# A change to a kernel

A Trainium2 kernel in Tile. Each change is traced through the code before it is run; then its result is given, and at the end why.

## The inputs

From the reference program:

~~~python
kernel_name = 'mk_cond_seq_d1_seqx_r2_a43de0'
~~~

The reference program's inputs, by name, type and shape:

~~~text
x: float32 [16, 512, 512]
cond_1024: float32 [16, 512]
mask_BxSxSx11_ik0: int32 [16, 512, 512, 11]
L0_cond_W_self: float32 [512, 1024]
L0_cond_b_self: float32 [512]
L0_cond_w_bias: float32 [11]
L0_cond_b_bias: float32 []
L0_cond_Wq: float32 [2, 512, 512]
L0_cond_bq: float32 [2, 512]
L0_cond_Wk: float32 [2, 512, 512]
L0_cond_bk: float32 [2, 512]
L0_cond_Wout: float32 [2, 16, 32, 512]
L0_cond_bout: float32 [2, 512]
~~~

## The kernel

This version passes the check below. Parts that the changes do not touch are left out, as marked.

~~~python
from contextlib import ExitStack
import concourse.bass as bass
import concourse.tile as tile
from concourse import mybir
from concourse._compat import with_exitstack
F32 = mybir.dt.float32
I32 = mybir.dt.int32
AF = mybir.ActivationFunctionType
ALU = mybir.AluOpType
AX = mybir.AxisListType
P = 128
NEG = -9000000000000000.0
@with_exitstack
def gat_kernel(
    ctx: ExitStack,
    tc: tile.TileContext,
    xT,
    xn,
    xkvT,
    qT,
    adj,
    wsT,
# ... lines 23 to 33 left out
):
    nc = tc.nc
    B, F, N = xT.shape
    NG, L = adj.shape[3], adj.shape[4]
    H, DH = 16, 32
    C = F // P
    HL = P // DH
    NT = N // P
    BM = B * NG
    S = 2 * NG
    W = H * S
    ND = NG - 1
    WD = H * 2 * ND
    R = P // HL
    HN = (N - NG) // 2
    SCALE = float(1.0 / DH**0.5)
    PSUM = bass.MemoryType.PSUM
    DRAM = bass.MemoryType.DRAM
    const = ctx.enter_context(tc.tile_pool(name="const", bufs=1))
    dram = ctx.enter_context(tc.tile_pool(name="dram", bufs=1, space=DRAM))
    load = ctx.enter_context(tc.tile_pool(name="load", bufs=2))
    sfp = ctx.enter_context(tc.tile_pool(name="sfp", bufs=3))
    msk = ctx.enter_context(tc.tile_pool(name="msk", bufs=2))
    ps_s = ctx.enter_context(tc.tile_pool(name="ps_s", bufs=2, space=PSUM))
    acc = {}
    def bank(name, at=None):
        tag = {} if at is None else {"bufs": 1}
        return acc["pool"].tile([P, 512], F32, tag="acc" if at is None else f"acc{at}", name=name, **tag)
    ctx.enter_context(tc.manual_schedule())
    ws_v = const.tile([P, C, F], F32, name="ws_v")
    ws_s = const.tile([P, 4, 2, F // 2], F32, name="ws_s")
    qw = const.tile([P, C, B], F32, name="qw")
    bo = const.tile([P, C], F32, name="bo")
    wb_sb = const.tile([P, L], F32, name="wb_sb")
    bb_sb = const.tile([P, 1], F32, name="bb_sb")
    kvn = const.tile([P, C, BM], F32, name="kvn")
    g0 = const.tile([P, C, WD], F32, name="g0")
    zero = const.tile([P, HL * 2 * DH], F32, name="zero")
    cq_d = dram.tile([B, H, 2, NG], F32, name="cq_d")
    EARLY = 5
    parts_of = ((0, EARLY), (EARLY, B))
    vw_d = [dram.tile([2, C, (hi - lo) * NG, P], F32, name=f"vw_d{lo}") for lo, hi in parts_of]
    bd_d = [dram.tile([C, hi - lo, 32, HL, 2, DH], F32, name=f"bd_d{lo}") for lo, hi in parts_of]
    g_d = dram.tile([C * C, P, B - 2, WD // C], F32, name="g_d")
    g1_d = dram.tile([C * C, P, WD // C], F32, name="g1_d")
    nz_d = dram.tile([B, N], F32, name="nz_d")
    xs, xns, rss, adjs, nzs, sfs, cqs, gs, vds = {}, {}, {}, {}, {}, {}, {}, {}, {}
    adds, fulls, wts, outs, held, conds, prods = {}, {}, {}, [], [None] * 3, {}, {}
    sums, parts, done, cleared = {}, {}, {}, []
    def behind(one, other):
        if other is not None:
            info = mybir.DependencyInfo(mybir.DependencyClass.Sync, mybir.DependencyReason.DATA)
            tc.add_manual_dep(one.ins, other.ins.name, info, reason="loads in turn")
    def load_x(b, ks=range(C), ins=None):
        if ks[0] == 0:
            xs[b] = load.tile([P, C, N], F32, tag="x", name=f"x{b}", bufs=3)
        at = slice(ks[0], ks[-1] + 1)
        behind(nc.sync.dma_start(xs[b][:, at], xT[b].rearrange("(c p) n -> p c n", p=P)[:, at]), ins)
    def load_xn(b, h, ins=None, js=slice(0, 2)):
        if js.start == 0:
            xns[b, h] = load.tile([P, 2, F], F32, tag="xn", name=f"xn{b}_{h}")
        rows = xn[b].rearrange("(p h j) f -> p h j f", h=2, j=2)[:, h]
        behind(nc.sync.dma_start(xns[b, h][:, js], rows[:, js]), ins)
    def load_adj(b, h, ins=None, ts=slice(0, 2)):
        if ts.start == 0:
            adjs[b, h] = load.tile([P, 2, S * L], I32, tag="adj", name=f"adj{b}_{h}", bufs=3)
        a = adj[b, h * 2 * P : (h + 1) * 2 * P].rearrange("(t p) d m l -> p t (d m l)", p=P)
        behind(nc.sync.dma_start(adjs[b, h][:, ts], a[:, ts]), ins)
    def load_cq(b, ins=None):
        cqs[b] = load.tile([P, HL, S], F32, tag="cq", name=f"cq{b}")
        for a in range(HL):
            behind(nc.sync.dma_start(
                cqs[b][bass.ts(a, R)].rearrange("p h m -> p (h m)"),
                cq_d[b : b + 1, bass.ts(a, HL)].rearrange("b h d m -> b (h d m)").partition_broadcast(R),
            ), ins if a == 0 else None)
    def load_keys(b, ks=range(C), ins=None):
        if ks[0] == 0:
            gs[b] = gp.tile([P, C, WD], F32, tag="g", name=f"g{b}")
        src = g1_d if b == 1 else g_d[:, :, b - 2]
        at = slice(C * ks[0], C * (ks[-1] + 1))
        to = gs[b].rearrange("p c (a w) -> p (c a) w", a=C)[:, at]
        behind(nc.sync.dma_start(to, src.rearrange("x p w -> p x w")[:, at]), ins)
    def load_values(b, ins=None):
        vds[b] = gp.tile([P, HL, 2, DH], F32, tag="vd", name=f"vd{b}", bufs=1)
        for c in range(C):
            behind(nc.sync.dma_start(
                vds[b][bass.ts(c, 32)].rearrange("p e i g -> p (e i g)"), bd_d[b >= EARLY][c, b if b < EARLY else b - EARLY].rearrange("r e i g -> r (e i g)")
            ), ins if c == 0 else None)
    def clear_first():
        n = C * EARLY * 32 // P
        nc.gpsimd.dma_start(
            bd_d[0].rearrange("c b r e i g -> (c b r) (e i g)").rearrange("(n p) w -> p n w", p=P),
            zero.unsqueeze(1).to_broadcast([P, n, HL * 2 * DH]),
        )
    def clear_rest(n, ins):
        rows = (B - EARLY) * 8
        to = bd_d[1][n // 2].rearrange("b r e i g -> (b r) (e i g)").rearrange("(n p) w -> p n w", p=rows)
        behind(nc.sync.dma_start(
            to[:, n % 2 * 2 : n % 2 * 2 + 2], zero[:rows].unsqueeze(1).to_broadcast([rows, 2, HL * 2 * DH])
        ), ins)
    def blocks(n):
        found = []
        bb = bd_d[n].rearrange("c b r e i g -> (c b) r e i g")
        vv = vw_d[n].rearrange("d c (b m) (e g) -> d (c b) m e g", m=NG, e=HL)
        for e in range(HL):
            for i in range(2):
                j = (e * S) // 32 + i
                for d in range(2):
                    lo = max(e * S + d * NG, 32 * j)
                    hi = min(e * S + (d + 1) * NG, 32 * j + 32)
                    if lo < hi:
                        m, r = lo - e * S - d * NG, lo - 32 * j
                        found.append((bb[:, r : r + hi - lo, e, i], vv[d, :, m : m + hi - lo, e]))
        return found
    def clears(b):
        at = cleared.count(b)
        cleared.append(b)
        if b < 3 and (b, at) != (0, 0):
            clear_rest(3 * b - 1 + at, done["exp" if at == 1 else "xsum"])
    def spill(n, queue=nc.sync):
        for _ in range(n):
            queue.dma_start(*copies.pop(0))
    def row_sum(b, j):
        if j == 0:
            rss[b] = msk.tile([P, 4], F32, tag="rs", name=f"rs{b}")
        t = xns[b, j // 2]
        nc.scalar.activation(t[:, j % 2], t[:, j % 2], AF.Identity, accum_out=rss[b][:, j : j + 1])
    def row_mask(b, queue=nc.sync):
        t = msk.tile([P, 4], F32, tag="nz4", name=f"nz4_{b}")
        nc.gpsimd.tensor_scalar(t, rss[b], 0.0, 0.0, ALU.is_equal, ALU.is_equal)
        queue.dma_start(nz_d[b].rearrange("(p j) -> p j", j=4), t)
    def load_nz(b, ins=None):
        nzs[b] = load.tile([P, N], F32, tag="nz", name=f"nz{b}")
        behind(nc.sync.dma_start(nzs[b], nz_d[b : b + 1].partition_broadcast(P)), ins)
    def row_sums(b):
        t = rss[b] = load.tile([P, 2, F], F32, tag="xn", name=f"rx{b}")[:, 0]
        nc.gpsimd.tensor_add(t, xs[b][:, 0], xs[b][:, 1])
        for k in range(2, C):
            nc.gpsimd.tensor_add(t, t, xs[b][:, k])
    def row_flags(b):
        ps = bank(f"ps_nz{b}")
        for a in range(HL):
            nc.tensor.matmul(ps[bass.ts(a, R), :N], ones[:, :R], rss[b], start=True, stop=True)
        nzs[b] = load.tile([P, N], F32, tag="nz", name=f"nz{b}")
        nc.vector.tensor_scalar(nzs[b], ps[:, :N], 0.0, None, ALU.not_equal)
    def weight_sums():
        (a11, a12), (a21, a22) = [[ws_v[:, 2 * j : 2 * j + 2, bass.ts(i, F // 2)] for j in range(2)] for i in range(2)]
        s1, s2, s3, s4 = (ws_s[:, i] for i in range(4))
        nc.gpsimd.tensor_add(s1, a21, a22)
        nc.gpsimd.tensor_sub(s2, s1, a11)
        nc.gpsimd.tensor_sub(s3, a11, a21)
        nc.gpsimd.tensor_sub(s4, a12, s2)
    def half(l):
        return slice(NG + l * HN, NG + (l + 1) * HN)
    def x_block(b, j, l):
        return xs[b][:, 2 * j : 2 * j + 2, half(l)]
    def x_sum(b, n):
        if b > 0:
            t = xsum.tile([P, 2, HN], F32, tag=f"t{n}", name=f"t{b}_{n}")
        else:
            if n == 1:
                held[0] = sfp.tile([P, C, N], F32, tag="sf", name="t0")
            t = held[0][:, n - 1, : 2 * HN].rearrange("p (k n) -> p k n", k=2)
        sums[b, n] = t
        one, two = {
            1: lambda: (x_block(b, 0, 1), x_block(b, 0, 0)),
            2: lambda: (x_block(b, 1, 1), sums[b, 1]),
            3: lambda: (x_block(b, 1, 1), x_block(b, 0, 1)),
            4: lambda: (x_block(b, 1, 0), sums[b, 2]),
        }[n]()
        done["xsum"] = nc.gpsimd.tensor_sub(t, one, two)
    def product(b, n):
# ... lines 206 to 221 left out
        for i in range(2):
            for k in range(2):
                for a in range(HL):
# ... lines 225 to 233 left out
                    else:
                        to = parts[b, "a"][i][bass.ts(a, R), :HN]
                        start, stop = (n, k) == (1, 0), (n, k) == (4, 1)
                    nc.tensor.matmul(to, lhs, x[:, k], start=start, stop=stop, skip_group_check=n != 2)
    def partial(b, f, l):
        to = block(b, f, l)
        for i in range(2):
            done["partial"] = nc.vector.scalar_tensor_tensor(
                to[:, i], nzs[b][:, half(l)], qw[:, 2 * f + i, b : b + 1], parts[b, "a"][i][:, :HN],
                ALU.mult, ALU.add,
            )
    def block(b, f, l):
        return sfs[b][:, 2 * f : 2 * f + 2, half(l)]
    def joined(b, key, f, l):
        done["joined"] = nc.vector.tensor_add(
            block(b, f, l), parts[b, key][:, : 2 * HN].rearrange("p (i n) -> p i n", i=2), block(b, f, l)
        )
    def new_self(b):
        sfs[b] = sfp.tile([P, C, N], F32, tag="sf", name=f"sf{b}")
        nc.scalar.copy(sfs[b][:, :, :NG], kvn[:, :, bass.ts(b, NG)])
    def mask_mul(b, h):
        a = adjs[b, h].rearrange("p t (m l) -> p (t m) l", l=L)
        p = prods[b, h] = (msk if h == 0 or b == 0 else xsum).tile(
            [P, 2 * S, L + 1], F32, tag="prod", name=f"prod{b}_{h}", bufs=1
        )
        if b == 0:
            nc.scalar.copy(p[:, :, :L], a)
            nc.gpsimd.tensor_mul(p[:, :, :L], p[:, :, :L], wb_sb.unsqueeze(1).to_broadcast([P, 2 * S, L]))
        else:
            for l in range(L):
                nc.scalar.activation(p[:, :, l], a[:, :, l], AF.Identity, scale=wb_sb[:, l : l + 1])
    def mask_count(b, h):
        a = adjs[b, h]
        cond = msk.tile([P, 2 * S], F32, tag="cond", name=f"cond{b}_{h}")
        nc.vector.tensor_reduce(cond, a.rearrange("p t (m l) -> p (t m) l", l=L), AX.X, ALU.add)
        nc.gpsimd.tensor_scalar(prods[b, h][:, :, L], cond, 0.0, NEG, ALU.is_le, ALU.mult)
    def mask_sum(b, h):
        add = conds[b, h] = msk.tile([P, 2 * S], F32, tag="add", name=f"add{b}_{h}")
        done["masks"] = nc.vector.tensor_reduce(add, prods.pop((b, h)), AX.X, ALU.add)
        adds[b, h] = msk.tile([P, 2, HL, S], F32, tag="both", name=f"both{b}_{h}")
    def mask_spread(b, h, quarters=range(4)):
        add = conds[b, h]
        for a in quarters:
            for g in range(HL):
                r = bass.ts(g, R)
                done["spread"] = nc.scalar.copy(adds[b, h][bass.ts(a, R), :, g], add[r].rearrange("p (t m) -> p t m", t=2))
    def full_add(b, nt):
        f = fulls[b, nt] = msk.tile([P, H * S], F32, tag="full", name=f"full{b}_{nt}").rearrange(
            "p (g h m) -> p g h m", g=HL, m=S
        )
        shape = [P, HL, HL, S]
        done["full"] = nc.gpsimd.tensor_add(
            f, cqs[b].unsqueeze(1).to_broadcast(shape),
            adds[b, nt // 2][:, nt % 2].unsqueeze(2).to_broadcast(shape),
        )
    def scores(b, nt, g, bank, ks=range(C), onto=None):
        keys = gs[b].rearrange("p c (a w) -> p c a w", a=HL)
        whole = len(ks) == C and onto is None
        if onto is not None:
            nc.tensor.matmul(
                bank[:, : H * NG], onto, fulls[b, nt][:, bass.ts(g, 2)].rearrange("p g h m -> p (g h m)"),
                start=True, stop=False, skip_group_check=True,
            )
        for j in range(2):
            for k in ks:
                for a in range(HL):
                    to, of = bank[bass.ts(a, R), bass.ts(j, WD // HL)], keys[:, k, a]
                    if onto is not None:
                        to = bank[bass.ts(a, R), bass.ts(j, H * NG // 2)].rearrange("p (h m) -> p h m", m=NG)[:, :, 1:]
                        of = of.rearrange("p (h m) -> p h m", m=ND)
                    nc.tensor.matmul(
                        to, sfs[b][:, k, bass.ds(nt * P + (2 * g + j) * R, R)], of,
                        start=(onto is None and k == 0 and (whole or j == 0)), stop=(k == C - 1 and (whole or j == 1)),
                        skip_group_check=onto is not None,
                    )
    def softmax_view(f):
        return f.rearrange("p (a g) h (d m) -> p a (g h d) m", a=2, m=NG)
    full = [P, 2, H, NG]
    def weigh(b, nt, ps, between=None):
        f = softmax_view(fulls.pop((b, nt)))
        done["mixed"] = nc.vector.tensor_add(
            f[:, :, :, 1:], ps[:, :, : WD // 2].rearrange("p g (h m) -> p g h m", m=ND), f[:, :, :, 1:]
        )
        mx = ps[:, 0, WD // 2 : WD // 2 + 2 * H].rearrange("p (g h) -> p g h", g=2)
        nc.vector.tensor_reduce(mx, f, AX.X, ALU.max)
        if between is not None:
            between()
        s = soft.tile(full, F32, tag="s", name=f"s{b}_{nt}", bufs=3)
        done["weigh"] = nc.vector.tensor_sub(s, f, mx.unsqueeze(3).to_broadcast(full))
        return s
    def expo(s):
        sw = s.rearrange("p a h m -> p (a h m)")
        done["exp"] = nc.scalar.activation(sw, sw, AF.Exp)
    def weigh_half(b, nt, bank, s, a):
        f = bank[:, : H * NG].rearrange("p (h m) -> p h m", m=NG)
        mx = soft.tile([P, H], F32, tag="mxh", name=f"mx{b}_{nt}{a}")
        nc.vector.tensor_reduce(mx, f, AX.X, ALU.max)
        nc.vector.tensor_sub(s[:, a], f, mx.unsqueeze(2).to_broadcast([P, H, NG]))
        nc.scalar.activation(s[:, a], s[:, a], AF.Exp)
    def normal_half(b, nt, s, a, engine):
        sm = soft.tile([P, H], F32, tag="smh", name=f"sm{b}_{nt}{a}")
        nc.vector.tensor_reduce(sm, s[:, a], AX.X, ALU.add)
        nc.vector.reciprocal(sm, sm)
        done["half"] = engine.tensor_mul(s[:, a], s[:, a], sm.unsqueeze(2).to_broadcast([P, H, NG]))
    def turn_half(b, nt, s, a):
        nc.vector.transpose(
            wts[b][:, nt, bass.ts(a, W // 2)], s[:, a].rearrange("p h m -> p (h m)")
        )
    def normal(b, nt, s):
        sm = soft.tile([P, 2, H], F32, tag="sm", name=f"sm{b}_{nt}")
        nc.vector.tensor_reduce(sm, s, AX.X, ALU.add)
        done["sum"] = nc.vector.reciprocal(sm, sm)
        done["normal"] = nc.gpsimd.tensor_mul(s, s, sm.unsqueeze(3).to_broadcast(full))
    def turn(b, nt, s):
        if nt == 0:
            wts[b] = work.tile([P, NT, W], F32, tag="wt", name=f"wt{b}")
        nc.vector.transpose(wts[b][:, nt], s.rearrange("p a h m -> p (a h m)"))
    def attend(b, banks, tiles=slice(0, NT), start=True, stop=True):
        wt = wts[b][:, tiles].rearrange("p t (g w) -> p (t g) w", g=HL)
        vd = vds[b].rearrange("p e i g -> p (e i g)")
        for i in range(2):
            for e in range(HL):
                for a in range(HL):
                    r = bass.ts(a, R)
                    nc.tensor.matmul(
                        banks[a][bass.ts(e, DH)].rearrange("p (t n) -> p t n", n=32),
                        vd[r, bass.ts(2 * e + i, DH)], wt[r, :, bass.ts(e * S // 32 + i, 32)],
                        start=start and i == 0, stop=stop and i == 1,
                    )
    def finish(b, o, banks):
        for c in range(C):
            done["add", c] = nc.vector.tensor_add(o[:, c], banks[c], sfs[b][:, c])
        for c in range(C):
            nc.scalar.activation(o[:, c], o[:, c], AF.Relu, bias=bo[:, c : c + 1])
    def residual(b, c, o):
        nc.gpsimd.tensor_add(o[:, c], o[:, c], xs[b][:, c])
        outs.append((b, c, o))
    def store():
        for b, c, o in outs:
            nc.sync.dma_start(out[b, bass.ts(c, P)], o[:, c])
        outs.clear()
    late = ctx.enter_context(tc.tile_pool(name="late", bufs=1))
    with tc.tile_pool(name="setup", bufs=1) as sp, tc.tile_pool(name="ps_acc", bufs=4, space=PSUM) as acc["pool"]:
        wq_sb = sp.tile([P, 2, C, F], F32, name="wq_sb")
        wo_sb = sp.tile([P, 2, C, F], F32, name="wo_sb")
        khD = sp.tile([P, 2 * C, B * ND], F32, name="khD")
        kvT = sp.tile([P, C, BM], F32, name="kvT")
        q_sb = sp.tile([P, C, B], F32, name="q_sb")
        sel = sp.tile([P, B], F32, name="sel")
        bs_sb = sp.tile([P, C], F32, name="bs_sb")
        bk_sb = sp.tile([P, 2, C], F32, name="bk_sb")
        bq_sb = sp.tile([P, 2, C], F32, name="bq_sb")
        bo_sb = sp.tile([P, 2, C], F32, name="bo_sb")
        bqw = sp.tile([P, 2, C], F32, name="bqw")
        bqbd = sp.tile([P, 2, C, DH], F32, name="bqbd")
        ones = sp.tile([P, P], F32, name="ones")
        br_sb = sp.tile([P, F], F32, name="br_sb")
        ws_q = load.tile([P, C, F], F32, tag="x", name="ws_q", bufs=3)
        wk_sb = [sfp.tile([P, C, F], F32, tag="sf", name=f"wk{d}") for d in range(2)]
        kvD = sfp.tile([P, C, N], F32, tag="sf", name="kvD")[:, :, : B * ND]
        with tc.tile_pool(name="setup_k", bufs=1) as sk:
            xkv = sk.tile([P, C, BM], F32, name="xkv")
            nzk = sk.tile([P, BM], F32, name="nzk")
            rsk = sk.tile([P, BM], F32, name="rsk")
            nc.vector.memset(ones, 1.0)
            ps_q = ps_s.tile([P, 2, 512], F32, tag="s", name="ps_q4")
# ... lines 400 to 409 left out
            for _ in range(7):
                nc.tensor.matmul(warm[:, :P], ones, ones, start=True, stop=True)
            def rows(sb, src, queue=nc.sync):
                queue.dma_start(sb, src.rearrange("(c p) f -> p c f", p=P))
            def kv_rows(k, queue=nc.sync):
                rows(xkv[:, k : k + 1], xkvT[bass.ts(k, P)])
                rows(ws_v[:, k : k + 1], wsT[bass.ts(k, P)], queue)
# ... lines 417 to 443 left out
            def kv_terms(fc, k):
                nc.tensor.matmul(
                    kv_ps[fc][:, :BM], ws_v[:, k, bass.ts(fc, P)], xkv[:, k],
                    start=(k == 0), stop=(k == C - 1),
                )
# ... lines 449 to 455 left out
            q4 = sk.tile([P, F], F32, name="q4")
# ... lines 457 to 460 left out
            ps = ps_s.tile([P, 2, 512], F32, tag="s", name="ps_q")
# ... lines 462 to 472 left out
            for fc in range(C):
                qp = sk.tile([P, B, NG], F32, tag="qp", name=f"qp{fc}", bufs=4)
# ... lines 475 to 504 left out
            def bias_terms(d, c):
                t = msk.tile([P, H * S], F32, tag="full", name=f"bqt{d}{c}")[:, :F]
                nc.vector.scalar_tensor_tensor(
                    t, wq_sb[:, d, c], 1.0, br_sb, ALU.mult, ALU.mult, accum_out=bqw[:, d, c : c + 1],
                )
            def biases():
                nc.vector.tensor_add(bqw, bqw, bq_sb)
                for hl in range(HL):
                    nc.scalar.activation(
                        bqbd[bass.ts(hl, DH), :, :, hl], bqw[bass.ts(hl, DH)], AF.Copy, scale=SCALE
                    )
                nc.gpsimd.tensor_add(bo, bo_sb[:, 0], bo_sb[:, 1])
                nc.gpsimd.tensor_add(bo, bo, bs_sb)
        with tc.tile_pool(name="setup_g", bufs=3) as sg:
# ... lines 519 to 536 left out
            ended = []
            def values(t, ds, k):
                rows = min(P, BM - t * P)
                if k == 0:
# ... lines 541 to 550 left out
            def value_pieces():
                while ended:
                    t, ds, ps = ended.pop()
                    rows = min(P, BM - t * P)
                    v = msk.tile([P, H * S], F32, tag="full", name=f"v{t}{ds[0]}")[:, :F]
# ... lines 556 to 563 left out
            stages = {"c": load.tile([P, 2, F], F32, tag="xn", name="c")}
            nc.gpsimd.memset(stages["c"][:, :, :BM], 0.0)
            def keys(runs):
                pairs = [ps_s.tile([P, 2, 512], F32, tag="s", name=f"ps_g{runs[0]}{i}") for i in range(2)]
# ... lines 568 to 578 left out
                for fc, hg, d, lo, hi in runs:
                    n = (hi - lo) * ND
                    if (fc, hg) not in stages:
                        stages[fc, hg] = (late if hg == C - 1 else sg).tile([P, B, HL, 2, ND], F32, tag="st", name=f"st{fc}{hg}")
# ... lines 583 to 597 left out
            def block_product(n):
                product(0, n)
                f, args = {
                    1: (partial, (0, 0, 0)), 2: (joined, (0, "d", 0, 0)), 6: (partial, (0, 0, 1)),
                    7: (partial, (0, 1, 1)), 5: (joined, (0, "c", 1, 1)), 4: (partial, (0, 1, 0)),
                    3: (joined, (0, "c", 0, 1)),
                }[n]
                f(*args)
# ... lines 606 to 632 left out
            for n, runs in enumerate(bursts):
# ... lines 634 to 640 left out
                if rest:
# ... lines 642 to 644 left out
                    continue
                first = n if first is None else first
                for kind in plan[n - first] if n - first < len(plan) else ():
                    f, args = steps[kind].pop(0)
# ... lines 649 to 677 left out
    acc["pool"] = ctx.enter_context(tc.tile_pool(name="ps_loop", bufs=1, space=PSUM))
    soft = ctx.enter_context(tc.tile_pool(name="soft", bufs=2))
    gp = ctx.enter_context(tc.tile_pool(name="gp", bufs=2))
    xsum = ctx.enter_context(tc.tile_pool(name="xsum", bufs=1))
    work = ctx.enter_context(tc.tile_pool(name="work", bufs=2))
    ident = ctx.enter_context(tc.tile_pool(name="one", bufs=1)).tile([P, P], F32, name="ident")
    with tc.manual_schedule():
        def put_self(banks, lo, hi, q):
            nc.tensor.matmul(
                banks[q][:, : (hi - lo) * P], ident, biased[:, q, lo * P : hi * P], start=True, stop=False
            )
        gs[0] = g0
        prev = None
        o = None
        banks = None
        for b in range(B):
            more = b + 1 < B
            if b == 1:
                nc.gpsimd.memset(ident, 0.0)
                nc.gpsimd.affine_select(
                    out=ident, in_=ident, pattern=[[-1, P]], compare_op=ALU.not_equal, fill=1.0,
                    base=0, channel_multiplier=1,
                )
            for nt in range(NT):
                last = not more
                final = last and nt == NT - 1
                store()
                if nt == 2 and last:
                    load_values(b)
                if final:
                    ps = [bank(f"ps_s{b}_{nt}{g}", g) for g in range(2)]
                else:
                    pair = ps_s.tile([P, 2, 512], F32, tag="s", name=f"ps_s{b}_{nt}")
                    ps = [pair[:, g] for g in range(2)]
                s = None
                if nt == 0:
# ... lines 714 to 717 left out
                    else:
# ... lines 719 to 736 left out
                        if more:
                            load_adj(b + 1, 0, done["masks"], slice(0, 1))
                        if b in (3, 4, 5):
                            copies = copies or blocks(1)
                            spill(1)
                    mask_spread(b, 1, (0, 1))
                    if b == 0:
                        load_adj(1, 0, done["spread"], slice(0, 1))
                    if last:
                        biased = work.tile([P, C, N], F32, tag="o", name="biased")
                        for c in (2, 3):
                            nc.scalar.activation(biased[:, c], sfs[b][:, c], AF.Identity, bias=bo[:, c : c + 1])
                    s = weigh(b, nt, pair)
                    expo(s)
                    mask_spread(b, 1, (2, 3))
                    if prev is not None:
                        turn(*prev)
                    full_add(b, 1)
                    if b == 0:
                        spill(6, nc.gpsimd)
                    if more:
                        x_sum(b + 1, 1)
                        load_adj(b + 1, 0, done["xsum"], slice(1, 2))
                        clears(b)
                        if b in (3, 4, 5):
                            spill(1)
                    else:
                        for c, lo in ((2, 0), (3, N - P)):
                            nc.gpsimd.tensor_add(biased[:, c, lo:], biased[:, c, lo:], xs[b][:, c, lo:])
                if nt == 1:
                    if b > 0:
                        joined(b, "c", 0, 1)
                    if b > 0 and more:
                        load_nz(b + 1, done["weigh"])
                        load_cq(b + 1, done["exp"])
# ... lines 772 to 775 left out
                    if more:
                        load_adj(b + 1, 1, done["normal"], slice(0, 1))
                    for g in range(2):
                        scores(b, nt, g, ps[g])
                    if last:
                        for c in (0, 1):
                            nc.scalar.activation(biased[:, c], sfs[b][:, c], AF.Identity, bias=bo[:, c : c + 1])
                    s = weigh(b, nt, pair)
                    expo(s)
                    turn(*prev)
                    if b == 0:
                        full_add(b, 2)
                    if more:
                        x_sum(b + 1, 2)
                        load_adj(b + 1, 1, done["xsum"], slice(1, 2))
                        clears(b)
                        if b in (3, 4, 5):
                            spill(1)
                        x_sum(b + 1, 3)
                        if b < B - 2:
                            load_xn(b + 2, 0, done["xsum"], slice(0, 1))
                    if b > 0:
                        full_add(b, 2)
                if nt == 2:
                    if more:
                        mask_mul(b + 1, 0)
                    else:
                        full_add(b, NT - 1)
                        for c in (0, 1):
                            nc.gpsimd.tensor_add(biased[:, c], biased[:, c], xs[b][:, c])
                    if b > 0:
                        banks = [bank(f"ps_o{b - 1}_{q}", q) for q in range(4)]
                        attend(b - 1, banks)
                        o = work.tile([P, C, N], F32, tag="o", name=f"o{b - 1}")
                        finish(b - 1, o, banks)
                        if b + 2 < B:
                            load_xn(b + 2, 0, done["add", 1], slice(1, 2))
                            load_xn(b + 2, 1, done["add", 3], slice(0, 1))
                            if b in (3, 4, 5):
                                spill(1)
                    else:
                        load_xn(2, 0, done["full"], slice(1, 2))
                    normal(*prev)
                    if b == 0:
                        load_xn(2, 1, done["sum"], slice(0, 1))
                    elif b < B - 2:
                        load_xn(b + 2, 1, done["sum"], slice(1, 2))
                    if more:
                        load_keys(b + 1, range(1), done["normal"])
                    for g in range(2):
                        scores(b, nt, g, ps[g])
                    if more:
                        product(b + 1, 1)
                        product(b + 1, 2)
                        new_self(b + 1)
                    s = weigh(b, nt, pair, (lambda: partial(b + 1, 0, 0)) if more else None)
                    expo(s)
                    if b == 0:
                        load_xn(2, 1, done["exp"], slice(1, 2))
                    turn(*prev)
                    if more:
                        full_add(b, NT - 1)
                        load_keys(b + 1, range(1, 2), done["full"])
                    if b > 0:
                        for c in (0, 1):
                            residual(b - 1, c, o)
                            store()
                if nt == 3 and more:
                    mask_count(b + 1, 0)
                    product(b + 1, 6)
# ... lines 846 to 855 left out
                    if b == 0:
                        nc.sync.dma_start(g_d[C * C - 1], stages[C - 1, C - 1][:, 2:])
                    mask_spread(b + 1, 0)
                    for g in range(2):
                        scores(b, nt, g, ps[g])
                    product(b + 1, 7)
                    product(b + 1, 5)
                    s = weigh(b, nt, pair, lambda: partial(b + 1, 1, 1))
                    expo(s)
                    if b == 0:
# ... lines 866 to 876 left out
                if final:
                    normal(*prev)
                    o_last = gp.tile([P, C, WD], F32, tag="g", name=f"o{b}")[:, :, :N]
                    pair = ps_s.tile([P, 2, 512], F32, tag="s", name=f"ps_o{b}_0")
                    most = [pair[:, q] for q in range(2)]
                    most += [bank(f"ps_o{b}_{q}", q) for q in (2, 3)]
                    for g in range(2):
                        scores(b, nt, g, ps[g], onto=ident)
                    for q in range(4):
                        put_self(most, 0, NT - 1, q)
                    s = soft.tile(full, F32, tag="s", name=f"s{b}_{nt}", bufs=3)
                    weigh_half(b, nt, ps[0], s, 0)
                    residual(b - 1, 2, o)
# ... lines 890 to 898 left out
        b = B - 1
        out_b = out[b].rearrange("(c p) n -> p c n", p=P)
        pair = ps_s.tile([P, 2, 512], F32, tag="s", name=f"ps_o{b}_0_2")
        rest = [pair[:, q] for q in range(2)]
        rest += [bank(f"ps_o{b}_{q}_2", q - 2) for q in (2, 3)]
        for lo, hi, banks in ((0, NT - 1, most), (NT - 1, NT, rest)):
            if banks is rest:
                for q in range(4):
                    put_self(rest, lo, hi, q)
            attend(b, [t[:, : (hi - lo) * P] for t in banks], slice(lo, hi), False)
        def end(lo, hi, banks, q):
            ns = slice(lo * P, hi * P)
            nc.vector.tensor_max(o_last[:, q, ns], banks[q][:, : (hi - lo) * P], xs[b][:, q, ns])
        def send(queue, c, lo, hi, n=2):
            queue.dma_start(out_b[:, c : c + n, lo * P : hi * P], o_last[:, c : c + n, lo * P : hi * P])
        w = (NT - 1) * P
        nc.scalar.activation(o_last[:, 3, :w], most[3][:, :w], AF.Relu)
        behind(nc.gpsimd.tensor_add(o_last[:, 3, :w], o_last[:, 3, :w], xs[b][:, 3, :w]), done["half"])
        for q in range(3):
            end(0, NT - 1, most, q)
            send(nc.scalar if q == 1 else nc.sync, q, 0, NT - 1, 1)
        send(nc.scalar, 3, 0, NT - 1, 1)
        for q in range(4):
            end(NT - 1, NT, rest, q)
            if q % 2:
                send(nc.scalar if q == 1 else nc.sync, q - 1, NT - 1, NT)
def kernel(**inputs):
    import numpy as np
    import concourse.bacc as bacc
    from concourse.bass_utils import run_bass_kernel_spmd
    given = {k: np.asarray(v) for k, v in inputs.items()}
    x = given["x"]
    mask = given["mask_BxSxSx11_ik0"]
    w = {k[len("L0_cond_"):]: v for k, v in given.items() if k.startswith("L0_cond_")}
    B, N, F = x.shape
    NG = 20
    def chunked(a):
        return np.moveaxis(a.reshape(*a.shape[:-1], F // P, P), -1, 0)
    host = {
        "xT": x.transpose(0, 2, 1),
        "xn": x,
        "xkvT": x[:, :NG].reshape(B * NG, F).T,
        "qT": chunked(given["cond_1024"]).transpose(0, 2, 1),
        "adj": np.stack([mask[:, :, :NG], mask[:, :NG].transpose(0, 2, 1, 3)], axis=2),
        "wsT": w["W_self"].T,
        "b_self": chunked(w["b_self"]),
        "b_row": w["b_self"].reshape(1, -1),
        "w_bias": w["w_bias"].reshape(1, -1),
        "b_bias": w["b_bias"].reshape(1, 1),
        "wq": w["Wq"],
        "bq": chunked(w["bq"]),
        "wkT": w["Wk"].transpose(0, 2, 1),
        "bk": chunked(w["bk"]),
        "woT": w["Wout"].reshape(2, F, F).transpose(0, 2, 1),
        "bout": chunked(w["bout"]),
    }
    nc = bacc.Bacc("TRN2", target_bir_lowering=False, num_devices=1)
    arrays, args = {}, []
    for name, a in host.items():
        a = np.ascontiguousarray(a)
        arrays[f"in_{name}"] = a
        args.append(nc.dram_tensor(f"in_{name}", a.shape, mybir.dt.from_np(a.dtype), kind="ExternalInput").ap())
    args.append(nc.dram_tensor("out_T", (B, F, N), F32, kind="ExternalOutput").ap())
    with tile.TileContext(nc) as tc:
        gat_kernel(tc, *args)
    r = run_bass_kernel_spmd(nc, [arrays], core_ids=[0])
    return np.ascontiguousarray(np.asarray(r.results[0]["out_T"]).transpose(0, 2, 1))
~~~

## The check

Each version is built for the chip and then run in the instruction-level simulator with its race detector on. The run must end, and the outputs must be finite and agree with the reference within bounds. A version can fail by a data race, a semaphore race, a deadlock, NaN or inf, wrong values, a read of memory that it has not written, or a refusal by the build. The simulator fills memory that was never written with NaN and refuses most reads of bytes that still belong to an earlier tile. Tile gives a tile its slot at its first write; tiles of one tag take their slots in the order in which the code first writes them, while other ready work may be reordered; a deadlock over slots is found when the kernel is built.

## Change 1, to the kernel above

~~~diff
--- before.py
+++ after.py
@@ -100,12 +100,12 @@
         a = adj[b, h * 2 * P : (h + 1) * 2 * P].rearrange("(t p) d m l -> p t (d m l)", p=P)
         behind(nc.sync.dma_start(adjs[b, h][:, ts], a[:, ts]), ins)
     def load_cq(b, ins=None):
-        cqs[b] = load.tile([P, HL, S], F32, tag="cq", name=f"cq{b}")
-        for a in range(HL):
+        cqs[b] = load.tile([P, 2, HL, S], F32, tag="cq", name=f"cq{b}")
+        for p in range(2):
             behind(nc.sync.dma_start(
-                cqs[b][bass.ts(a, R)].rearrange("p h m -> p (h m)"),
-                cq_d[b : b + 1, bass.ts(a, HL)].rearrange("b h d m -> b (h d m)").partition_broadcast(R),
-            ), ins if a == 0 else None)
+                cqs[b][bass.ts(p, P // 2)].rearrange("p c h m -> p (c h m)"),
+                cq_d[b : b + 1, bass.ts(p, H // 2)].rearrange("b h d m -> b (h d m)").partition_broadcast(P // 2),
+            ), ins if p == 0 else None)
     def load_keys(b, ks=range(C), ins=None):
         if ks[0] == 0:
             gs[b] = gp.tile([P, C, WD], F32, tag="g", name=f"g{b}")
@@ -114,11 +114,12 @@
         to = gs[b].rearrange("p c (a w) -> p (c a) w", a=C)[:, at]
         behind(nc.sync.dma_start(to, src.rearrange("x p w -> p x w")[:, at]), ins)
     def load_values(b, ins=None):
-        vds[b] = gp.tile([P, HL, 2, DH], F32, tag="vd", name=f"vd{b}", bufs=1)
-        for c in range(C):
+        vds[b] = gp.tile([P, 2, HL, 2, DH], F32, tag="vd", name=f"vd{b}", bufs=1)
+        for a in range(HL):
+            of = bd_d[b >= EARLY][a // 2 * 2 : a // 2 * 2 + 2, b if b < EARLY else b - EARLY]
             behind(nc.sync.dma_start(
-                vds[b][bass.ts(c, 32)].rearrange("p e i g -> p (e i g)"), bd_d[b >= EARLY][c, b if b < EARLY else b - EARLY].rearrange("r e i g -> r (e i g)")
-            ), ins if c == 0 else None)
+                vds[b][bass.ts(a, R)].rearrange("p c e i g -> p c (e i g)"), of.rearrange("c r e i g -> r c (e i g)")
+            ), ins if a == 0 else None)
     def clear_first():
         n = C * EARLY * 32 // P
         nc.gpsimd.dma_start(
@@ -270,21 +271,22 @@
     def mask_sum(b, h):
         add = conds[b, h] = msk.tile([P, 2 * S], F32, tag="add", name=f"add{b}_{h}")
         done["masks"] = nc.vector.tensor_reduce(add, prods.pop((b, h)), AX.X, ALU.add)
-        adds[b, h] = msk.tile([P, 2, HL, S], F32, tag="both", name=f"both{b}_{h}")
+        adds[b, h] = msk.tile([P, 2, 2, S], F32, tag="both", name=f"both{b}_{h}")
     def mask_spread(b, h, quarters=range(4)):
         add = conds[b, h]
         for a in quarters:
-            for g in range(HL):
-                r = bass.ts(g, R)
-                done["spread"] = nc.scalar.copy(adds[b, h][bass.ts(a, R), :, g], add[r].rearrange("p (t m) -> p t m", t=2))
+            p, u = bass.ts(a // 2, P // 2), a % 2
+            done["spread"] = nc.scalar.copy(
+                adds[b, h][p, :, u], add[bass.ts(u, P // 2)].rearrange("p (t m) -> p t m", t=2)
+            )
     def full_add(b, nt):
         f = fulls[b, nt] = msk.tile([P, H * S], F32, tag="full", name=f"full{b}_{nt}").rearrange(
             "p (g h m) -> p g h m", g=HL, m=S
         )
         shape = [P, HL, HL, S]
         done["full"] = nc.gpsimd.tensor_add(
-            f, cqs[b].unsqueeze(1).to_broadcast(shape),
-            adds[b, nt // 2][:, nt % 2].unsqueeze(2).to_broadcast(shape),
+            f, cqs[b][:, nt % 2].unsqueeze(1).to_broadcast(shape),
+            adds[b, nt // 2].rearrange("p t u m -> p (t u) m").unsqueeze(2).to_broadcast(shape),
         )
     def scores(b, nt, g, bank, ks=range(C), onto=None):
         keys = gs[b].rearrange("p c (a w) -> p c a w", a=HL)
@@ -297,12 +299,13 @@
         for j in range(2):
             for k in ks:
                 for a in range(HL):
-                    to, of = bank[bass.ts(a, R), bass.ts(j, WD // HL)], keys[:, k, a]
+                    at = nt // 2 * 2 * P + (2 * g + j) * 2 * R + a % 2 * R
+                    to, of = bank[bass.ts(a, R), bass.ts(j, WD // HL)], keys[:, k, a // 2 * 2 + nt % 2]
                     if onto is not None:
                         to = bank[bass.ts(a, R), bass.ts(j, H * NG // 2)].rearrange("p (h m) -> p h m", m=NG)[:, :, 1:]
                         of = of.rearrange("p (h m) -> p h m", m=ND)
                     nc.tensor.matmul(
-                        to, sfs[b][:, k, bass.ds(nt * P + (2 * g + j) * R, R)], of,
+                        to, sfs[b][:, k, bass.ds(at, R)], of,
                         start=(onto is None and k == 0 and (whole or j == 0)), stop=(k == C - 1 and (whole or j == 1)),
                         skip_group_check=onto is not None,
                     )
@@ -337,7 +340,7 @@
         done["half"] = engine.tensor_mul(s[:, a], s[:, a], sm.unsqueeze(2).to_broadcast([P, H, NG]))
     def turn_half(b, nt, s, a):
         nc.vector.transpose(
-            wts[b][:, nt, bass.ts(a, W // 2)], s[:, a].rearrange("p h m -> p (h m)")
+            wts[b][:, nt % 2, nt // 2, bass.ts(a, W // 2)], s[:, a].rearrange("p h m -> p (h m)")
         )
     def normal(b, nt, s):
         sm = soft.tile([P, 2, H], F32, tag="sm", name=f"sm{b}_{nt}")
@@ -346,23 +349,27 @@
         done["normal"] = nc.gpsimd.tensor_mul(s, s, sm.unsqueeze(3).to_broadcast(full))
     def turn(b, nt, s):
         if nt == 0:
-            wts[b] = work.tile([P, NT, W], F32, tag="wt", name=f"wt{b}")
-        nc.vector.transpose(wts[b][:, nt], s.rearrange("p a h m -> p (a h m)"))
-    def attend(b, banks, tiles=slice(0, NT), start=True, stop=True):
-        wt = wts[b][:, tiles].rearrange("p t (g w) -> p (t g) w", g=HL)
-        vd = vds[b].rearrange("p e i g -> p (e i g)")
+            wts[b] = work.tile([P, 2, 2, W], F32, tag="wt", name=f"wt{b}")
+        nc.vector.transpose(wts[b][:, nt % 2, nt // 2], s.rearrange("p a h m -> p (a h m)"))
+    def spread_out(t, a):
+        return t[:, a // 2 * 2 : a // 2 * 2 + 2].rearrange("p c (n u r) -> p c u n r", u=2, r=R)[:, :, a % 2]
+    def attend(b, banks, spans, start=True, stop=True):
         for i in range(2):
-            for e in range(HL):
-                for a in range(HL):
-                    r = bass.ts(a, R)
-                    nc.tensor.matmul(
-                        banks[a][bass.ts(e, DH)].rearrange("p (t n) -> p t n", n=32),
-                        vd[r, bass.ts(2 * e + i, DH)], wt[r, :, bass.ts(e * S // 32 + i, 32)],
-                        start=start and i == 0, stop=stop and i == 1,
-                    )
+            for c, at, lo, hi in spans:
+                for e in range(HL):
+                    for a in range(HL):
+                        r = bass.ts(a, R)
+                        wt = wts[b][:, c, lo:hi].rearrange("p l (g w) -> p (l g) w", g=HL)
+                        nc.tensor.matmul(
+                            banks[a][bass.ts(e, DH), bass.ds(at, (hi - lo) * P)].rearrange("p (n r) -> p n r", r=R),
+                            vds[b][r, c, e, i], wt[r, :, bass.ts(e * S // 32 + i, 32)],
+                            start=start and i == 0 and at == 0, stop=stop and i == 1, skip_group_check=True,
+                        )
     def finish(b, o, banks):
-        for c in range(C):
-            done["add", c] = nc.vector.tensor_add(o[:, c], banks[c], sfs[b][:, c])
+        for a in range(HL):
+            done["add", a] = nc.vector.tensor_add(
+                spread_out(o, a), banks[a].rearrange("p (c n r) -> p c n r", c=2, r=R), spread_out(sfs[b], a)
+            )
         for c in range(C):
             nc.scalar.activation(o[:, c], o[:, c], AF.Relu, bias=bo[:, c : c + 1])
     def residual(b, c, o):
@@ -682,10 +689,27 @@
     work = ctx.enter_context(tc.tile_pool(name="work", bufs=2))
     ident = ctx.enter_context(tc.tile_pool(name="one", bufs=1)).tile([P, P], F32, name="ident")
     with tc.manual_schedule():
-        def put_self(banks, lo, hi, q):
-            nc.tensor.matmul(
-                banks[q][:, : (hi - lo) * P], ident, biased[:, q, lo * P : hi * P], start=True, stop=False
+        def put_self(bank, a, ns):
+            for lo in range(ns.start, ns.stop, N // 2):
+                n = min(N // 2, ns.stop - lo)
+                nc.tensor.matmul(
+                    bank[:, bass.ds(lo - ns.start, n)], ident, biased[:, a, bass.ds(lo, n)],
+                    start=lo == ns.start, stop=False, skip_group_check=True,
+                )
+        def put_bias(c):
+            nc.scalar.activation(
+                biased[:, c // 2 * 2 : c // 2 * 2 + 2].rearrange("p u (c n r) -> p n c u r", c=2, r=R)[:, :, c % 2],
+                sfs[b][:, c].rearrange("p (n u r) -> p n u r", u=2, r=R), AF.Identity, bias=bo[:, c : c + 1],
             )
+        def add_x(a, lo):
+            for c in range(2):
+                at = slice(max(lo, c * N // 2), (c + 1) * N // 2)
+                if at.start < at.stop:
+                    nc.gpsimd.tensor_add(
+                        biased[:, a, at].rearrange("p (n r) -> p n r", r=R),
+                        biased[:, a, at].rearrange("p (n r) -> p n r", r=R),
+                        spread_out(xs[b], a)[:, c, at.start // R - c * 8 :],
+                    )
         gs[0] = g0
         prev = None
         o = None
@@ -745,7 +769,7 @@
                     if last:
                         biased = work.tile([P, C, N], F32, tag="o", name="biased")
                         for c in (2, 3):
-                            nc.scalar.activation(biased[:, c], sfs[b][:, c], AF.Identity, bias=bo[:, c : c + 1])
+                            put_bias(c)
                     s = weigh(b, nt, pair)
                     expo(s)
                     mask_spread(b, 1, (2, 3))
@@ -761,8 +785,8 @@
                         if b in (3, 4, 5):
                             spill(1)
                     else:
-                        for c, lo in ((2, 0), (3, N - P)):
-                            nc.gpsimd.tensor_add(biased[:, c, lo:], biased[:, c, lo:], xs[b][:, c, lo:])
+                        for a, lo in ((2, 0), (3, N - P)):
+                            add_x(a, lo)
                 if nt == 1:
                     if b > 0:
                         joined(b, "c", 0, 1)
@@ -779,7 +803,7 @@
                         scores(b, nt, g, ps[g])
                     if last:
                         for c in (0, 1):
-                            nc.scalar.activation(biased[:, c], sfs[b][:, c], AF.Identity, bias=bo[:, c : c + 1])
+                            put_bias(c)
                     s = weigh(b, nt, pair)
                     expo(s)
                     turn(*prev)
@@ -802,10 +826,10 @@
                     else:
                         full_add(b, NT - 1)
                         for c in (0, 1):
-                            nc.gpsimd.tensor_add(biased[:, c], biased[:, c], xs[b][:, c])
+                            add_x(c, 0)
                     if b > 0:
                         banks = [bank(f"ps_o{b - 1}_{q}", q) for q in range(4)]
-                        attend(b - 1, banks)
+                        attend(b - 1, banks, ((0, 0, 0, 2), (1, N // 2, 0, 2)))
                         o = work.tile([P, C, N], F32, tag="o", name=f"o{b - 1}")
                         finish(b - 1, o, banks)
                         if b + 2 < B:
@@ -883,7 +907,7 @@
                     for g in range(2):
                         scores(b, nt, g, ps[g], onto=ident)
                     for q in range(4):
-                        put_self(most, 0, NT - 1, q)
+                        put_self(most[q], q, slice(0, N - P))
                     s = soft.tile(full, F32, tag="s", name=f"s{b}_{nt}", bufs=3)
                     weigh_half(b, nt, ps[0], s, 0)
                     residual(b - 1, 2, o)
@@ -901,27 +925,38 @@
         pair = ps_s.tile([P, 2, 512], F32, tag="s", name=f"ps_o{b}_0_2")
         rest = [pair[:, q] for q in range(2)]
         rest += [bank(f"ps_o{b}_{q}_2", q - 2) for q in (2, 3)]
-        for lo, hi, banks in ((0, NT - 1, most), (NT - 1, NT, rest)):
-            if banks is rest:
-                for q in range(4):
-                    put_self(rest, lo, hi, q)
-            attend(b, [t[:, : (hi - lo) * P] for t in banks], slice(lo, hi), False)
-        def end(lo, hi, banks, q):
-            ns = slice(lo * P, hi * P)
-            nc.vector.tensor_max(o_last[:, q, ns], banks[q][:, : (hi - lo) * P], xs[b][:, q, ns])
-        def send(queue, c, lo, hi, n=2):
-            queue.dma_start(out_b[:, c : c + n, lo * P : hi * P], o_last[:, c : c + n, lo * P : hi * P])
-        w = (NT - 1) * P
-        nc.scalar.activation(o_last[:, 3, :w], most[3][:, :w], AF.Relu)
-        behind(nc.gpsimd.tensor_add(o_last[:, 3, :w], o_last[:, 3, :w], xs[b][:, 3, :w]), done["half"])
-        for q in range(3):
-            end(0, NT - 1, most, q)
-            send(nc.scalar if q == 1 else nc.sync, q, 0, NT - 1, 1)
-        send(nc.scalar, 3, 0, NT - 1, 1)
-        for q in range(4):
-            end(NT - 1, NT, rest, q)
-            if q % 2:
-                send(nc.scalar if q == 1 else nc.sync, q - 1, NT - 1, NT)
+        attend(b, most, ((0, 0, 0, 2), (1, N // 2, 0, 1)), False)
+        for a in range(HL):
+            put_self(rest[a], a, slice(N - P, N))
+        attend(b, rest, ((1, 0, 1, 2),), False)
+        pieces = ((0, 0, 8, 0), (1, 0, 4, N // 2))
+        last = (1, 4, 8, 0)
+        def end(bank, a, piece):
+            c, lo, hi, at = piece
+            nc.vector.tensor_max(
+                spread_out(o_last, a)[:, c, lo:hi],
+                bank[:, bass.ds(at, (hi - lo) * R)].rearrange("p (n r) -> p n r", r=R),
+                spread_out(xs[b], a)[:, c, lo:hi],
+            )
+        def send(queue, q, lo=0, hi=N):
+            queue.dma_start(out_b[:, q, lo:hi], o_last[:, q, lo:hi])
+        for c, lo, hi, at in pieces:
+            to = spread_out(o_last, 3)[:, c, lo:hi]
+            nc.scalar.activation(to, most[3][:, bass.ds(at, (hi - lo) * R)].rearrange("p (n r) -> p n r", r=R), AF.Relu)
+            behind(nc.gpsimd.tensor_add(to, to, spread_out(xs[b], 3)[:, c, lo:hi]), done["half"])
+        for a in range(2):
+            for piece in pieces:
+                end(most[a], a, piece)
+        send(nc.sync, 0)
+        send(nc.scalar, 1, 0, N // 2)
+        for piece in pieces:
+            end(most[2], 2, piece)
+        send(nc.sync, 2)
+        send(nc.scalar, 3, 0, N // 2)
+        for a in range(HL):
+            end(rest[a], a, last)
+            if a % 2:
+                send(nc.scalar if a == 1 else nc.sync, a, N // 2, N)
 def kernel(**inputs):
     import numpy as np
     import concourse.bacc as bacc
~~~

### Trace

1. Hunks in order.
- `load_cq`: `cq` becomes [P,2,HL,S], two DMAs of 64 partitions each.
- `load_values`: `vd` doubles to [P,2,HL,2,DH], two chunks per quadrant.
- `mask_sum`, `mask_spread`, `full_add`: `both` becomes [P,2,2,S], copies span 64 partitions, `full_add` reads all of `adds[b, nt//2]`.
- `scores`: new node offset `at`, key group `a//2*2 + nt%2`.
- `turn_half`, `turn`: `wt` is [P,2,2,W].
- `spread_out`, `attend`, `finish`: new column layout (c n r) in the output banks, new start flags.
- `put_self`, `put_bias`, `add_x`: `biased` in the bank layout.
- Call sites and the tail: new spans, `end`, `send`.
Sizes: `NG`=20, S=40, W=640, R=32, C=4; banks of 512 added to `sfs[b][:, c]` give N=512, NT=4.

2. Scores layout. For tile nt, quadrant a, column block q=2g+j: nodes nt//2·256 + q·64 + (a%2)·32 onward, head group a//2·2 + nt%2. For nt=0: a=0 nodes q·64, group 0; a=3 nodes q·64+32, group 2. For nt=3, q=3, a=3: at = 256+192+32 = 480, ending at 512, group 3. Tiles 0/1 cover nodes 0..255 over all four groups, tiles 2/3 nodes 256..511. Flags are unchanged.

3. Does `cq` match? Partitions 0..63 get heads 0..7 as (c h), partitions 64..127 heads 8..15; each side holds 8·40 = 320 values. `cqs[b][:, nt % 2]` on quadrant a is group a//2·2 + nt%2, as in step 2.

4. Mask values. `add` of half h holds node h·256 + t·128 + partition. `full_add` takes g=(t u)=2t+u. Scores need, on partition (a%2)·32+r of either half, node h·256 + g·64 + (a%2)·32 + r = h·256 + t·128 + u·64 + (partition mod 64). The copy writes `adds[b, h][p, :, u]` from `add[bass.ts(u, P // 2)]`, exactly that node. Quarters 0..3 map to (p,u) = (0,0),(0,1),(1,0),(1,1), covering the tile. The copies shift partitions 64→0 and 0→64 over 64 lanes; the Trainium skill, SBUF — State Buffer, takes an operand's partitions from dim 0, which these slices respect.

5. Who writes `adds` before the read, now that nt=0 reads the whole tile? `full_add(b, 1)` reads `adds[b,0]`, written by `mask_spread(b + 1, 0)` with all four quarters in the previous batch. `full_add(b, 2)` reads `adds[b,1]` after `(0, 1)` and `(2, 3)` at nt=0. The old `adds[..][:, nt % 2]` already needed all four quarters on the partition axis, so the unprinted `full_add(b, 0)` call has no new writer to wait for.

6. A moved read: tile 0 now reads `sfs` nodes up to 255 and tile 1 the same range; before, tile 0 read 0..127. HN = 246, so `half(0)` = 20..265 and `half(1)` = 266..511. Is `half(0)` complete before tile 0? Its contributions are `partial(.,0,0)`, `joined "d" 0,0`, `partial(.,1,0)`, all needed by the old tile 0 for columns 20..127 too. The last `half(1)` piece, `joined(b, "c", 0, 1)`, sits at the top of nt=1; tile 2 (256..511) comes later. The lines of nt=0 and of `product` are partly left out. Tile 0 calls with partial `ks` keep their slicing.

7. Another moved read: keys. `load_keys` loads by k, all four groups together, so the changed group index needs no earlier load. The `g_d[C*C-1]` store at b=0 concerns batches from 2 on, loaded by whole k slices through tracked reads.

8. Values. Quadrant a gets chunks a//2·2 and +1 as c; `of` is [2,32,HL,2,DH], rearranged "r c (e i g)", 32 rows of 2×256. `wts[b][:, c, l]` holds nt with nt%2=c, nt//2=l; on quadrant a its group is a//2·2+c, so `vds[b][r, c, e, i]` is the right chunk. The 32×32 transpose leaves key index on partitions; `(l g)` runs n = l·4+q, node = n·64 + (a%2)·32 + r. `spread_out` splits N as (n u r) = 8·2·32 with u=a%2 and chunk a//2·2+c. They agree.

9. Do the start flags in `attend` accumulate correctly? Each (bank a, quadrant e) receives: i=0,c=0 with start, columns 0..255; i=0,c=1 without start, columns 256..511; then i=1 for both. The Trainium skill, PSUM — Partial Sum Buffer, says a first matmul clears the bits of the whole bank on its quadrants, so the c=1 write finds clear bits and overwrites; i=1 accumulates. The groups use disjoint columns, as that idiom demands. Row tile a writes only `banks[a]`, so different row tiles stay in different banks. Moving size is 8·32 = 256, matching `(hi - lo) * P`.

10. `finish`: `spread_out(o, a)` is [P,2,8,32], the bank view [P,2,8,32]; three free dims, one PSUM input. Four values of a cover all of `o`. `done["add", 1]` and `done["add", 3]` still exist. The ReLU per chunk follows tracked writes.

11. `put_bias(c)`: the target is `biased[:, c//2·2+u]`, columns (c%2, n, r), view [P,8,2,32]; the source `sfs[b][:, c]` as (n u r) matches. Calls (2,3) fill `biased[:, 2:4]` wholly before `add_x(2,0)` and `add_x(3,384)`; calls (0,1) at nt=1 precede `add_x(0..1,0)` at nt=2.

12. `add_x(3, 384)`: c=0 gives slice(384,256), skipped; c=1 gives 384..512, x from n = 12−8 = 4 on, four blocks. `add_x(2,0)`: c=1 starts at 256//32−8 = 0. So `biased[:,3,:384]` lacks x, and that part uses ReLU then `tensor_add`; all else uses max(z+x, x). Consistent.

13. `put_self(most[q], q, 0:384)`: lo=0 with start, 256 columns; lo=256 without, 128 columns onto cleared bits, overwriting. Spans (0,0,0,2) and (1,256,0,1) accumulate on 0..383: c=0 needs tiles 0 and 2, c=1,l=0 needs tile 1. `rest` gets `biased[384:512]` = c=1, n=4..7, and span (1,0,1,2) reads `wts[:,1,1]`, tile 3, which `turn_half` writes. The full-row identity matmul shares banks with row-tile matmuls; Tile adds only queue order there, and matmuls complete in order per the Trainium skill, TensorE: Matmul & The Clock Gate. For `rest`, all four `put_self` precede the attend, and the first attend write into `rest[0]` is three matmuls after its seed.

14. Tail coverage. Chunk 0 needs a=0,1 with c=0, all n: written before `send(nc.sync, 0)`. Chunk 1 nodes 0..255 need a=0,1, c=1, n 0..3: written. Chunk 2, and chunk 3 nodes 0..255, take a=3 from the ReLU path and a=2 from `end`. The last loop sends chunk 1 (a=1) and chunk 3 (a=3), nodes 256..511, after both u are written. Every output element is stored once. The chunk-1 send and later writes of n 4..7 touch disjoint bytes.

15. Space per partition: `vd` +1024 B; `cq` 640→1280 B over two buffers, +1280 B; `both` 1280→640 B over two, −1280 B. Net about +1 KiB in the loop phase, zero in setup; the total cannot be formed from printed lines. Tag counts and allocation order are unchanged.

16. Every index map agrees and every new read has a writer. The riskiest new access is the c=1 matmul without start in `attend`, closed by `start=start and i == 0 and at == 0` clearing the bank first. Remaining risks are the added KiB and unprinted callers. A pass is expected.

Verdict before the run: it passes the check (chance of passing: 80 in 100).

### Result

The version passed the check. It also gave the right result on a Trainium2 chip.

## Why change 1 passed

A near version failed with a data race:

~~~text
PsumBankConflict: PSUM bank conflict (core 0): PE WRITE(ps_o0_1_1876) and the earlier PE WRITE(ps_o0_1_1876) both use PSUM bank 5, partitions 0-31, and nothing orders them: the earlier instruction is PE instruction #1058 and engine PE is only synchronized with PE instructions through #992. PSUM collision: two Tensor Engine matmuls from different row tiles (stationary operands at SBUF partitions 32 and 0, tiling mode 32x32) write the same PSUM bank quadrant (partitions 0-31 and 0-31) without ordering. The PE array runs different row tiles of one tiling mode concurrently; on trn2 this is NRT error 1004 (PSUM_COLLISION) at 4 or more fp32 columns per matmul and silently wrong sums at 1-2 columns [cut]
~~~

From that version to this one (the hunks that bear on the fault; 7 others are left out):

~~~diff
--- before.py
+++ after.py
@@ -352,24 +352,23 @@
             wts[b] = work.tile([P, 2, 2, W], F32, tag="wt", name=f"wt{b}")
         nc.vector.transpose(wts[b][:, nt % 2, nt // 2], s.rearrange("p a h m -> p (a h m)"))
-    def attend(b, banks, spans=((0, 2), (0, 2)), start=True, stop=True):
+    def spread_out(t, a):
+        return t[:, a // 2 * 2 : a // 2 * 2 + 2].rearrange("p c (n u r) -> p c u n r", u=2, r=R)[:, :, a % 2]
+    def attend(b, banks, spans, start=True, stop=True):
         for i in range(2):
-            for step in range(2):
+            for c, at, lo, hi in spans:
                 for e in range(HL):
                     for a in range(HL):
-                        r, p, u = bass.ts(a, R), a // 2, a % 2
-                        c = (step + u) % 2
-                        lo, hi = spans[c]
-                        if lo == hi:
-                            continue
+                        r = bass.ts(a, R)
                         wt = wts[b][:, c, lo:hi].rearrange("p l (g w) -> p (l g) w", g=HL)
-                        to = banks[2 * p + c][bass.ts(e, DH)].rearrange("p (n u r) -> p n u r", u=2, r=R)
                         nc.tensor.matmul(
-                            to[:, :, u], vds[b][r, c, e, i], wt[r, :, bass.ts(e * S // 32 + i, 32)],
-                            start=start and i == 0 and step == 0, stop=stop and i == 1 and step == 1,
-                            skip_group_check=True,
+                            banks[a][bass.ts(e, DH), bass.ds(at, (hi - lo) * P)].rearrange("p (n r) -> p n r", r=R),
+                            vds[b][r, c, e, i], wt[r, :, bass.ts(e * S // 32 + i, 32)],
+                            start=start and i == 0 and at == 0, stop=stop and i == 1, skip_group_check=True,
                         )
     def finish(b, o, banks):
-        for c in range(C):
-            done["add", c] = nc.vector.tensor_add(o[:, c], banks[c], sfs[b][:, c])
+        for a in range(HL):
+            done["add", a] = nc.vector.tensor_add(
+                spread_out(o, a), banks[a].rearrange("p (c n r) -> p c n r", c=2, r=R), spread_out(sfs[b], a)
+            )
         for c in range(C):
             nc.scalar.activation(o[:, c], o[:, c], AF.Relu, bias=bo[:, c : c + 1])
~~~

The layout change gives each row tile a the nodes n·64 + (a%2)·32 and the chunks a//2·2 + c, so two row tiles feed each output chunk. The weak place is the PSUM target in `attend`.

The rule, in the message: matmuls from different row tiles of one tiling mode collide in one bank quadrant unless synchronized.

The near version kept one bank per chunk, `banks[2 * p + c]` with `c = (step + u) % 2`. At e=0, step 0, a=1 (stationary at partition 32) writes bank 1; at step 1, a=0 (partition 0) writes bank 1 again, partitions 0-31. That matches `ps_o0_1_1876` and "partitions 32 and 0". The pair is likely matmuls 2 and 17 of `attend`, 15 apart, with only queue order between them. That version on a chip: not run.

The passing version writes `banks[a][bass.ts(e, DH), bass.ds(at, (hi - lo) * P)]`, as the original kernel wrote `banks[a]`: in `attend` a bank sees row tile a alone. Both chunks share it at columns 0..255 and 256..511, and `start=start and i == 0 and at == 0` clears the bits once per quadrant. `spread_out`, `put_bias` and `add_x` carry the resulting (c n r) order through `finish` and the tail.

The trace in hindsight. Step 9 decided it: "Row tile a writes only `banks[a]`", with the start flags; step 16 ranked the flags above that line.

Step 13 is false in "three matmuls after its seed": the seeds of `rest[1]`, `rest[2]` and `rest[3]` lie between, so it is the fourth. Its closure by completion order and distance does not hold for row tiles: the near pair was likely 15 apart and was refused. The message's rule covers row tiles of one tiling mode; the `ident` seed uses all 128 rows.

Steps 5, 6 and 7 rested on left-out lines. The pass shows no unwritten read at those callers and settles the added 1024 B of step 15.

To carry over. When a change remaps which nodes or heads a 32-row tile handles, list for every PSUM bank and quadrant the start partitions of the stationary operands that write it. Two different row tiles of one tiling mode in that list need synchronization, or a separate bank or quadrant; issue order and disjoint columns do not separate them.
